# Pool program start-up: order of the constant memsets, their waits and the first layer-norm inverse deviations

A Trainium2 kernel in raw Bass, reviewed for correctness before it was run.

## The reference

~~~python
import numpy as np
import jax
import jax.numpy as jnp
def _softmax(x, axis=-1):
    return jax.nn.softmax(x, axis=axis)
def _gelu(x):
    return jax.nn.gelu(x, approximate=True)
def _silu(x):
    return jax.nn.silu(x)
def _sigmoid(x):
    return jax.nn.sigmoid(x)
def _layernorm(x, axis=-1, eps=1e-05):
    m = jnp.mean(x, axis=axis, keepdims=True)
    v = jnp.var(x, axis=axis, keepdims=True)
    return (x - m) / jnp.sqrt(v + eps)
def _scatter_add(tgt, idx, src, axis=0):
    return tgt.at[idx].add(src)
def _segment_sum(src, seg, n):
    return jax.ops.segment_sum(src, seg, n)
kernel_name = 'mk_sandwich_d1_jaxref_r8_7b3f67'
def setup_inputs(seed: int=0):
    np.random.seed(seed)
    _w = jnp.asarray
    def _L0_attn_setup():
        import jax, jax.numpy as jnp
        import numpy as np
        B, S, D, H, HD = (2, 256, 128, 16, 64)
        key = jax.random.key(seed)
        ks = jax.random.split(key, 5)
        sc = 1.0 / np.sqrt(D)
        return {'x': jax.random.normal(ks[0], (B, S, D), jnp.float32), 'Wq': jax.random.normal(ks[1], (D, H, HD), jnp.float32) * sc, 'bq': jnp.zeros((H, HD), jnp.float32), 'Wk': jax.random.normal(ks[2], (D, H, HD), jnp.float32) * sc, 'bk': jnp.zeros((H, HD), jnp.float32), 'Wv': jax.random.normal(ks[3], (D, H, HD), jnp.float32) * sc, 'bv': jnp.zeros((H, HD), jnp.float32), 'Wo': jax.random.normal(ks[4], (H, HD, D), jnp.float32) * (1.0 / np.sqrt(H * HD)), 'bo': jnp.zeros((D,), jnp.float32)}
    _L0_attn_in = _L0_attn_setup()
    def _L0_ffn_setup():
        import jax, jax.numpy as jnp
        import numpy as np
        D_MODEL, D_FF, RANK = (128, 512, 32)
        B, S = (4, 512)
        key = jax.random.key(seed)
        ks = jax.random.split(key, 7)
        return {'x': jax.random.normal(ks[0], (B, S, D_MODEL), dtype=jnp.float32), 'U1': jax.random.normal(ks[1], (D_MODEL, RANK), dtype=jnp.float32) * 0.02, 'V1': jax.random.normal(ks[2], (RANK, D_FF), dtype=jnp.float32) * 0.02, 'b1': jnp.zeros((D_FF,), dtype=jnp.float32), 'U2': jax.random.normal(ks[3], (D_FF, RANK), dtype=jnp.float32) * 0.02, 'V2': jax.random.normal(ks[4], (RANK, D_MODEL), dtype=jnp.float32) * 0.02, 'b2': jnp.zeros((D_MODEL,), dtype=jnp.float32)}
    _L0_ffn_in = _L0_ffn_setup()
    _d = {'L0_attn_x': _L0_attn_in['x'], 'L0_attn_Wq': _L0_attn_in['Wq'], 'L0_attn_bq': _L0_attn_in['bq'], 'L0_attn_Wk': _L0_attn_in['Wk'], 'L0_attn_bk': _L0_attn_in['bk'], 'L0_attn_Wv': _L0_attn_in['Wv'], 'L0_attn_bv': _L0_attn_in['bv'], 'L0_attn_Wo': _L0_attn_in['Wo'], 'L0_attn_bo': _L0_attn_in['bo'], 'L0_ffn_U1': _L0_ffn_in['U1'], 'L0_ffn_V1': _L0_ffn_in['V1'], 'L0_ffn_b1': _L0_ffn_in['b1'], 'L0_ffn_U2': _L0_ffn_in['U2'], 'L0_ffn_V2': _L0_ffn_in['V2'], 'L0_ffn_b2': _L0_ffn_in['b2']}
    _x0 = _d['L0_attn_x']
    _d['L0_attn_x'] = jax.random.normal(jax.random.fold_in(jax.random.key(seed), 1), (2, 2048, 128), dtype=_x0.dtype)
    del _x0
    return _d
def reference(L0_attn_x, L0_attn_Wq, L0_attn_bq, L0_attn_Wk, L0_attn_bk, L0_attn_Wv, L0_attn_bv, L0_attn_Wo, L0_attn_bo, L0_ffn_U1, L0_ffn_V1, L0_ffn_b1, L0_ffn_U2, L0_ffn_V2, L0_ffn_b2):
    def _L0_attn_ref(x, Wq, bq, Wk, bk, Wv, bv, Wo, bo):
        import jax, jax.numpy as jnp
        import numpy as np
        B, S, D, H, HD = (2, 256, 128, 16, 64)
        q = jnp.einsum('bsd,dhk->bshk', x, Wq) + bq
        k = jnp.einsum('bsd,dhk->bshk', x, Wk) + bk
        v = jnp.einsum('bsd,dhk->bshk', x, Wv) + bv
        depth = q.shape[-1]
        q = q / jnp.sqrt(jnp.asarray(depth, q.dtype))
        attn = jnp.einsum('bqhd,bkhd->bhqk', q, k)
        attn = jax.nn.softmax(attn, axis=-1)
        out = jnp.einsum('bhqk,bkhd->bqhd', attn, v)
        return jnp.einsum('bqhd,hdm->bqm', out, Wo) + bo
    def _L0_ffn_ref(x, U1, V1, b1, U2, V2, b2):
        import jax, jax.numpy as jnp
        import numpy as np
        D_MODEL, D_FF, RANK = (128, 512, 32)
        B, S = (4, 512)
        P = jnp.einsum('bsd,dr->bsr', x, U1)
        H = jax.nn.gelu(jnp.einsum('bsr,rf->bsf', P, V1) + b1)
        Q = jnp.einsum('bsf,fr->bsr', H, U2)
        return jnp.einsum('bsr,rd->bsd', Q, V2) + b2
    x = L0_attn_x
    x = x + _layernorm(_L0_attn_ref(_layernorm(x, axis=-1), L0_attn_Wq, L0_attn_bq, L0_attn_Wk, L0_attn_bk, L0_attn_Wv, L0_attn_bv, L0_attn_Wo, L0_attn_bo), axis=-1)
    x = x + _layernorm(_L0_ffn_ref(_layernorm(x, axis=-1), L0_ffn_U1, L0_ffn_V1, L0_ffn_b1, L0_ffn_U2, L0_ffn_V2, L0_ffn_b2), axis=-1)
    return x
_drawn_inputs = setup_inputs
def setup_inputs(seed=0):
    import zlib
    import numpy as np
    out = dict(_drawn_inputs(seed))
    spreads = {'L0_attn_bq': (0.0, 0.269),
     'L0_attn_bk': (0.0, 0.8),
     'L0_attn_bv': (0.0, 0.1),
     'L0_attn_bo': (0.0, 0.1),
     'L0_ffn_b1': (0.0, 0.408),
     'L0_ffn_b2': (0.0, 0.1)}
    factors = {'L0_ffn_U1': 8.0, 'L0_ffn_V1': 8.0, 'L0_ffn_U2': 3.36, 'L0_ffn_V2': 2.795}
    for name, (base, spread) in spreads.items():
        noise = np.random.default_rng([zlib.crc32(name.encode()), seed]).standard_normal(out[name].shape)
        drawn = base * np.exp(spread * noise) if base else spread * noise
        out[name] = jnp.asarray(drawn.astype(out[name].dtype))
    for name, factor in factors.items():
        out[name] = (out[name] * factor).astype(out[name].dtype)
    return out
~~~

## The kernel before

This version failed with a data race:

~~~text
RaceCondition: Serialization hazard (Pool instruction with Q7 core 4 writing SBUF partitions 64-79 then Pool instruction with Q7 core 0 writing SBUF partitions 64-79): the earlier instruction is Pool instruction #14 and engine Pool is only synchronized with Pool instructions through #13 when the current instruction issues; two Q7 cores both reading, or both writing, the same 16 SBUF partitions at the same time can corrupt data and hang the Pool engine (seen on trn2 hardware). Make the Pool engine wait for the earlier instruction's completion before it issues the current one.
Earlier instruction:
I-968 :  PL TensorTensor wait:S[eps_added]>=2 out=[dt.float32@ln_rstd_set+4:[[12, 128], [1, 4]]] in=[dt.float32@ln_var_set+4:[[12, 128], [1, 4]], dt.float32@minus_half_set:[[4, 128], [1, 4]]] op=AluOpType.pow  update:S[rstd_done]++1
Current instruction:
I-970 :  PL Memset out=[dt.float32@one_row_set+8192:[[128, 1], [1, 128]]] mode=Const constant=1065353216  update:S[const_ready]++1
~~~

Parts that the change does not touch are left out, as marked.

~~~python
import concourse.bass as bass
from concourse import mybir
from contextlib import ExitStack
F32 = mybir.dt.float32
F32R = mybir.dt.float32r
ALU = mybir.AluOpType
ACT = mybir.ActivationFunctionType
AX = mybir.AxisListType
P = 128
B, S, D = 2, 2048, 128
H, HD = 16, 64
FF, RANK = 512, 32
EPS = 1e-5
PAIRS = H // 2
T = S // P
CH = 512
NC = S // CH
TC = CH // P
SCALE = float(HD) ** -0.5
UNITS = PAIRS * B
CHUNKS = UNITS * NC
STEPS = CHUNKS * T
DOUBLES = STEPS // 2
PER_CHUNK = T // 2
RING = 6
Q_RING = 4
M_RING = 3
LEAD = 20
DVE_TILES = [0, 1, 4, 7, 10, 13]
POOL_TILES = [t for t in range(T) if t not in DVE_TILES]
DVE_ADDS, POOL_ADDS = len(DVE_TILES) - 1, len(POOL_TILES) - 1
K_AT = {(0, 0): 0, (0, 3): 1, (1, 0): 2, (1, 3): 3}
V_AT = {(2, 0): 0, (2, 3): 1, (3, 0): 2, (3, 3): 3}
SUM_AT, L_AT, DENOM_OUT_AT, RECIP_AT, NEG_MAX_AT, NORM_AT, Y_AT = 1, 2, 3, 5, 5, 6, 7
Q_AT, M_AT = 4, 6
WEIGHTS_AT = 1
NG = B * NC
FFN_BASE = [488, 492, 496, 500, 504, 508, 512, 515]
NORM1, X1, NORM2 = 0, 1, 2
FFN_PE = dict(xT=7, p=9, h0=11, h1=12, h2=13, h3=14, q=16, z=18)
LOW, NORM3, OUT = 5, 9, 10
END_SUM, END_L, END_WO, END_Y = DOUBLES, DOUBLES + 1, DOUBLES + 2, DOUBLES + 2
LAST = FFN_BASE[-1] + OUT + 1
FREE_AT = (STEPS - LEAD) // 2
SPLIT = 3 * RANK
# ... lines 46 to 57 left out
FFN_BANK = ffn_banks()
def build(nc, x, Wq, bq, Wk, bk, Wv, bv, Wo, bo, U1, V1, b1, U2, V2, b2, out):
# ... lines 60 to 69 left out
    with ctx:
        def sb(name, shape, dt=F32):
            return ctx.enter_context(nc.sbuf_tensor(name, shape, dt))
        ident = sb("ident", [P, P])
        ones = sb("ones", [P, HD])
        one_row = sb("one_row", [P, P], F32R)
        m_rows = sb("m_rows", [P, M_RING, CH], F32R)
        xnT = sb("xnT", [P, B * S])
        y_acc = sb("y_acc", [P, B * T, D])
# ... lines 79 to 93 left out
        denom = sb("denom", [P, CH])
        denom_col = sb("denom_col", [P, CH // HD])
        o_sb = sb("o_sb", [P, CH])
        max_part = sb("max_part", [P, 2, 2, TC, NC])
# ... lines 98 to 117 left out
        denom_dram = nc.dram_tensor("denom_scratch", (2, CH), F32, kind="Internal").ap()
        def psum(name, shape):
            return ctx.enter_context(nc.psum_tensor(name, shape, F32))
# ... lines 121 to 124 left out
        bank = {"s00": score_ps[0][:, 0, :], "s01": score_ps[0][:, 1, :], "s10": score_ps[1][:, 0, :],
                "s11": score_ps[1][:, 1, :], "x0": max_ps[:, 0, :], "x1": max_ps[:, 1, :],
                "o": o_ps[:], "misc": misc_ps[:]}
        names = """half_ready ident_ready const_ready x_in0 x_in1 x_late0 x_late1 eps_added stats_done mv_done rstd_done xn_done
            xnT_ps_ready xnT_done y_init w_in0 w_in1 k_ps q_ps v_ps m_ps k_hi_done q_hi_done k_evac q_evac k_split q_split v_done
            m_evac m_dma0 m_dma1 m_dma2 score_ready exp_done pv_done dve_sum_done pool_sum_done sum_all_done denom_ps_ready
            denom_copied col_dma recip_done scratch_dma denom_dma o_copied o_norm_done wo_ps_ready y_done max_ready max_done
            neg_max_done""".split()
        s = {n: ctx.enter_context(nc.semaphore(n)) for n in names}
# ... lines 134 to 137 left out
        W_DMA_N = 7 * 16
        f_names = """v1_high v1_split f_low f_ep1 f_ep2 f_ep3 ffn_w_in g_in0 g_in1 f_st1 f_mv1 f_rs1 f_yn f_x1 f_st2 f_mv2 f_rs2 f_xn f_xT_ps f_xT f_p_ps f_p
            f_h_ps f_h f_q_ps f_q f_z_ps f_z f_st3 f_mv3 f_rs3 f_zn f_out out_dma0 out_dma1""".split()
        f = {n: ctx.enter_context(nc.semaphore(n)) for n in f_names}
        g_in = [f["g_in0"], f["g_in1"]]
        out_dma = [f["out_dma0"], f["out_dma1"]]
        FFN_W_N = 16 * (3 + 3 + 1 + 1 + FF // P + 1)
# ... lines 145 to 150 left out
        def half(h):
            return slice(h * HD, (h + 1) * HD)
        FIRST_MAX_PS = [max_ps, score_ps[0], score_ps[1]]
        FIRST_XT_BANK = ["s00", "s01"] * 2 + ["o"] * 4
        FIRST_K_BANK = ["s10", "s11", "x0", "x1"]
        FIRST_V_BANK = ["s00", "s01", "s10", "s11"]
        LATE_X_AFTER = {3: 4, 7: 5, 11: 6, 15: 7}
        def max_ps_of(n):
            return FIRST_MAX_PS[n % 3] if n < LEAD else max_ps
        class Pe:
# ... lines 161 to 240 left out
            def scores(self, st):
# ... lines 242 to 259 left out
                for h in range(2):
                    last = nc.tensor.matmul(score_ps[j][:, h, :], one_row[half(h), :], m_rows[half(h), G % M_RING, :],
                                            start=False, stop=True)
                last.then_inc(s["score_ready"], 1)
# ... lines 264 to 275 left out
            def denominators(self, G):
                self.pe.wait_ge(s["sum_all_done"], G + 1)
                ps = self.take("misc", "L", G)
                for h in range(2):
                    last = nc.tensor.matmul(ps[half(h), :], ones[:], sum_all[:, h, :], start=True, stop=True)
                last.then_inc(s["denom_ps_ready"], 1)
            def out_projection(self, G):
# ... lines 283 to 332 left out
        def pe_program(pe):
            me = Pe(pe)
            pe.wait_ge(s["const_ready"], 1)
            for g in range(NC):
                me.transpose_x(g)
# ... lines 338 to 504 left out
            ins.then_inc(mv_sem, 1)
        def normalise(dve, tiles, outs, slot, mv_sem, rstd_sem, out_sem, n):
            dve.wait_ge(mv_sem, n + 1)
            dve.wait_ge(rstd_sem, n + 1)
            for t in range(TC):
                nc.vector.tensor_scalar(outs[t], tiles[t], ln_mv[:, slot, t, 0:1], ln_rstd[:, slot, t:t + 1],
                                        ALU.subtract, ALU.mult).then_inc(out_sem, 1)
        def x_tiles(g):
            return [(xg[:, g % 2] if g < NG - 2 else late_x[g % 2])[:, t, :] for t in range(TC)]
        def dve_x_statistics(dve, g):
            if g < NG - 2:
                dve.wait_ge(x_in[g % 2], 16 * (g // 2 + 1))
            else:
                dve.wait_ge(x_late[g % 2], 16)
            statistics(dve, x_tiles(g), g % 2, s["stats_done"], s["mv_done"], g)
        def dve_x_normalise(dve, g):
            if g >= 2:
                dve.wait_ge(s["xnT_ps_ready"], g - 1)
            normalise(dve, x_tiles(g), [first_xn[:, g % 2, t, :] for t in range(TC)], g % 2,
                      s["mv_done"], s["rstd_done"], s["xn_done"], g)
        def dve_v(dve, u, c, name="misc"):
            dve.wait_ge(s["v_ps"], u * NC + c + 1)
            if u >= 2 and c == 0:
                dve.wait_ge(s["pv_done"], (u - 1) * NC * T)
            nc.vector.tensor_tensor(v_sb[:, u % B, c * TC:(c + 1) * TC, :], bank[name].rearrange("p (t n) -> p t n", t=TC),
                                    b_v[:, u // B % 2, :].unsqueeze(1).to_broadcast([P, TC, P]), ALU.add).then_inc(s["v_done"], 1)
        def dve_max(dve, n):
            G, qt, kc = n // T, n % T // NC, n % NC
            dve.wait_ge(s["max_ready"], n + 1)
            if n % T == 0 and G >= 2:
                dve.wait_ge(s["neg_max_done"], G - 1)
            nc.vector.reduce_max(max_part[:, G % 2, :, qt, kc], max_ps_of(n)[:], AX.X).then_inc(s["max_done"], 1)
        def dve_neg_max(dve, G):
            dve.wait_ge(s["max_done"], (G + 1) * T)
            if G >= 2:
                dve.wait_ge(s["m_ps"], G - 1)
            nc.vector.tensor_reduce(neg_max[:, G % 2, :], max_part[:, G % 2].rearrange("p h q k -> p (h q) k"), AX.X, ALU.max,
                                    negate=True).then_inc(s["neg_max_done"], 1)
        def add_tile(eng, st, tiles, done, total):
            G, kt = st // T, st % T
            k, adds = tiles.index(kt), len(tiles) - 1
            if k == 0:
                return
            eng.wait_ge(s["exp_done"], st + 1)
            if k == 1:
                if G:
                    eng.wait_ge(s["sum_all_done"], G)
                so_far = probs[:, (st - kt + tiles[0]) % RING]
            else:
                eng.wait_ge(done, G * adds + k - 1)
                so_far = total[:]
            eng.tensor_tensor(total[:], so_far, probs[:, st % RING], ALU.add).then_inc(done, 1)
        def dve_sum_all(dve, G):
            dve.wait_ge(s["dve_sum_done"], (G + 1) * DVE_ADDS)
            dve.wait_ge(s["pool_sum_done"], (G + 1) * POOL_ADDS)
            if G:
                dve.wait_ge(s["denom_ps_ready"], G)
            nc.vector.tensor_tensor(sum_all[:], dve_sum[:], pool_sum[:], ALU.add).then_inc(s["sum_all_done"], 1)
        def dve_recip(dve, G):
            dve.wait_ge(s["col_dma"], 32 * (G + 1))
            nc.vector.reciprocal(denom_col[:], denom_col[:]).then_inc(s["recip_done"], 1)
        def dve_norm(dve, G):
            dve.wait_ge(s["denom_dma"], 32 * (G + 1))
            dve.wait_ge(s["o_copied"], G + 1)
            nc.vector.tensor_tensor(o_sb[:], o_sb[:], denom[:], ALU.mult).then_inc(s["o_norm_done"], 1)
        def dve_y(dve, G):
            dve.wait_ge(s["wo_ps_ready"], G + 1)
            if G == 0:
                dve.wait_ge(s["y_init"], 17)
            g = G // NC % B * NC + G % NC
            part = y_acc[:, g * TC:(g + 1) * TC, :]
            nc.vector.tensor_tensor(part, bank["misc"].rearrange("p (t n) -> p t n", t=TC), part, ALU.add).then_inc(s["y_done"], 1)
        def dve_ffn(dve, n):
            def tiles(g):
                x1 = y_acc[:, g * TC:(g + 1) * TC, :]
                return x1, [x1[:, t, :] for t in range(TC)], [z_sb[:, g % 2, t, :] for t in range(TC)]
            for g in ffn_at(n, NORM3):
                x1, x1_t, z_t = tiles(g)
                j = g % 2
                dve.wait_ge(f["f_z_ps"], g + 1)
                if g >= 2:
                    dve.wait_ge(out_dma[j], 16 * (g // 2))
                nc.vector.tensor_tensor(z_sb[:, j], bank[FFN_BANK["z", g]].rearrange("p (t d) -> p t d", t=TC),
                                        b2r[:].unsqueeze(1).to_broadcast([P, TC, D]), ALU.add).then_inc(f["f_z"], 1)
                dve.wait_ge(f["f_z"], g + 1)
                statistics(dve, z_t, 1, f["f_st3"], f["f_mv3"], g)
            for g in ffn_at(n, OUT):
                x1, x1_t, z_t = tiles(g)
                normalise(dve, z_t, z_t, 1, f["f_mv3"], f["f_rs3"], f["f_zn"], g)
                dve.wait_ge(f["f_zn"], TC * (g + 1))
                nc.vector.tensor_tensor(z_sb[:, g % 2], z_sb[:, g % 2], x1, ALU.add).then_inc(f["f_out"], 1)
            for g in ffn_at(n, NORM2):
                x1, x1_t, z_t = tiles(g)
                if g >= 2:
                    dve.wait_ge(f["f_xT_ps"], g - 1)
                normalise(dve, x1_t, [xn[:, g % 2, t, :] for t in range(TC)], 0, f["f_mv2"], f["f_rs2"], f["f_xn"], g)
            for g in ffn_at(n, X1):
                x1, x1_t, z_t = tiles(g)
                normalise(dve, x1_t, x1_t, 2, f["f_mv1"], f["f_rs1"], f["f_yn"], g)
                dve.wait_ge(f["f_yn"], TC * (g + 1))
                dve.wait_ge(g_in[g % 2], 16 * (g // 2 + 1))
                nc.vector.tensor_tensor(x1, x1, xg[:, g % 2], ALU.add).then_inc(f["f_x1"], 1)
                dve.wait_ge(f["f_x1"], g + 1)
                statistics(dve, x1_t, 0, f["f_st2"], f["f_mv2"], g)
            for g in ffn_at(n, NORM1):
                x1, x1_t, z_t = tiles(g)
                dve.wait_ge(s["y_done"], (PAIRS * B - B + g // NC) * NC + g % NC + 1)
                statistics(dve, x1_t, 2, f["f_st1"], f["f_mv1"], g)
        def dve_low(dve, n):
            for g in ffn_at(n, LOW):
                j = g % 2
                if g == 0:
                    dve.wait_ge(f["v1_high"], 1)
                    nc.vector.tensor_tensor(v1_third, v1_f32[2 * RANK:SPLIT], v1_third.bitcast(F32),
                                            ALU.subtract).then_inc(f["v1_split"], 2)
                dve.wait_ge(f["f_p"], g + 1)
                nc.vector.tensor_tensor(pT_low[j], bank[FFN_BANK["p", g]][RANK:2 * RANK, :], pT_low[j].bitcast(F32),
                                        ALU.subtract).then_inc(f["f_low"], 1)
        def dve_program(dve):
            dve_x_statistics(dve, 0)
            for g in range(1, NC):
                dve_x_statistics(dve, g)
                dve_x_normalise(dve, g - 1)
            dve_x_normalise(dve, NC - 1)
            for c in range(NC):
                dve_v(dve, 0, c, FIRST_V_BANK[c])
            for n in range(LEAD):
                dve_max(dve, n)
                if n + 2 in LATE_X_AFTER:
                    dve_x_statistics(dve, LATE_X_AFTER[n + 2])
                if n in LATE_X_AFTER:
                    dve_x_normalise(dve, LATE_X_AFTER[n])
                if n == T - 1:
                    dve_neg_max(dve, 0)
            for n in range(DOUBLES):
                G, u, c, d = n // PER_CHUNK, n // (PER_CHUNK * NC), n // PER_CHUNK % NC, n % PER_CHUNK
                if (c, d) in V_AT and u + 1 < UNITS:
                    dve_v(dve, u + 1, V_AT[c, d])
                dve_low(dve, n)
                if 2 * n + LEAD < STEPS:
                    dve_max(dve, 2 * n + LEAD)
                if d == SUM_AT and G:
                    dve_sum_all(dve, G - 1)
                if d == RECIP_AT and G:
                    dve_recip(dve, G - 1)
                if d == Y_AT and G:
                    dve_y(dve, G - 1)
                if 2 * n + LEAD < STEPS:
                    dve_max(dve, 2 * n + LEAD + 1)
                if d == NEG_MAX_AT and G + 1 < CHUNKS:
                    dve_neg_max(dve, G + 1)
                if d == NORM_AT and G:
                    dve_norm(dve, G - 1)
                for st in (2 * n, 2 * n + 1):
                    if st % T in DVE_TILES:
                        add_tile(dve, st, DVE_TILES, s["dve_sum_done"], dve_sum)
                dve_ffn(dve, n)
            for n in range(DOUBLES, LAST):
                dve_low(dve, n)
                if n == END_SUM:
                    dve_sum_all(dve, CHUNKS - 1)
                if n == END_L:
                    G = CHUNKS - 1
                    dve.wait_ge(s["denom_ps_ready"], G + 1)
                    dve.wait_ge(s["o_norm_done"], G)
                    nc.vector.reciprocal(denom[:], bank["misc"]).then_inc(s["denom_copied"], 1)
                    dve.wait_ge(s["denom_copied"], G + 1)
                    dve.wait_ge(s["pv_done"], STEPS)
                    dve.wait_ge(s["wo_ps_ready"], G)
                    nc.vector.tensor_tensor(o_sb[:], o_ps[:], denom[:], ALU.mult).then_inc(s["o_norm_done"], 1)
                if n == END_Y:
                    dve_y(dve, CHUNKS - 1)
                dve_ffn(dve, n)
        def pool_k(pool, u, c):
            n = u * NC + c
            pool.wait_ge(s["k_evac"], n + 1)
            cols = slice(c * CH, (c + 1) * CH)
            nc.gpsimd.tensor_tensor(k_lo[:, u % B, cols], k_f32[:], k_hi[:, u % B, cols].bitcast(F32), ALU.subtract).then_inc(s["k_split"], 1)
        def pool_q(pool, G):
            pool.wait_ge(s["q_evac"], G + 1)
            nc.gpsimd.tensor_tensor(q_lo[:, G % Q_RING, :], q_f32[:], q_hi[:, G % Q_RING, :].bitcast(F32), ALU.subtract).then_inc(s["q_split"], 1)
        def inverse_deviation(pool, slot, mv_ready, added, rstd_ready, n):
            pool.wait_ge(mv_ready, n + 1)
            nc.gpsimd.tensor_scalar(ln_var[:, slot, :], ln_mv[:, slot, :, 1], EPS, None, ALU.add).then_inc(added, 1)
            pool.wait_ge(added, n + 1)
            nc.gpsimd.tensor_tensor(ln_rstd[:, slot, :], ln_var[:, slot, :], minus_half[:], ALU.pow).then_inc(rstd_ready, 1)
        def pool_ffn(pool, n):
            for g in ffn_at(n, NORM3):
                inverse_deviation(pool, 1, f["f_mv3"], f["f_ep3"], f["f_rs3"], g)
            for g in ffn_at(n, X1):
                inverse_deviation(pool, 0, f["f_mv2"], f["f_ep2"], f["f_rs2"], g)
            for g in ffn_at(n, NORM1):
                inverse_deviation(pool, 2, f["f_mv1"], f["f_ep1"], f["f_rs1"], g)
        def pool_program(pool):
            nc.gpsimd.memset(minus_half[:], -0.5).then_inc(s["half_ready"], 1)
            pool.wait_ge(s["half_ready"], 1)
            nc.gpsimd.memset(ident[:], 0.0).then_inc(s["ident_ready"], 1)
            pool.wait_ge(s["ident_ready"], 1)
            nc.gpsimd.affine_select(out=ident[:], in_=ident[:], compare_op=ALU.not_equal, fill=1.0, base=0,
                                    pattern=[[-1, P]], channel_multiplier=1).then_inc(s["const_ready"], 1)
            def first_rstd(g):
                inverse_deviation(pool, g % 2, s["mv_done"], s["eps_added"], s["rstd_done"], g)
            first_rstd(0)
            nc.gpsimd.memset(ones[:], 1.0).then_inc(s["const_ready"], 1)
            nc.gpsimd.memset(one_row[:].bitcast(F32), 0.0).then_inc(s["const_ready"], 1)
            pool.wait_ge(s["const_ready"], 3)
            first_rstd(1)
            for h in range(2):
                nc.gpsimd.memset(one_row[h * HD:h * HD + 1, :].bitcast(F32), 1.0).then_inc(s["const_ready"], 1)
            first_rstd(2)
            nc.gpsimd.memset(m_rows[:].bitcast(F32), 0.0).then_inc(s["const_ready"], 1)
            first_rstd(3)
            for c in range(NC):
                pool_k(pool, 0, c)
            pool_q(pool, 0)
            pool_q(pool, 1)
            for g in range(NC, NG):
                first_rstd(g)
            for n in range(DOUBLES):
                G, u, c, d = n // PER_CHUNK, n // (PER_CHUNK * NC), n // PER_CHUNK % NC, n % PER_CHUNK
                if (c, d) in K_AT and u + 1 < UNITS:
                    pool_k(pool, u + 1, K_AT[c, d])
                if d == Q_AT and G + 2 < CHUNKS:
                    pool_q(pool, G + 2)
                for st in (2 * n, 2 * n + 1):
                    if st % T in POOL_TILES:
                        add_tile(pool, st, POOL_TILES, s["pool_sum_done"], pool_sum)
                pool_ffn(pool, n)
            for n in range(DOUBLES, LAST):
                pool_ffn(pool, n)
        def sp_weights(sp, i):
            if i >= 2:
                done = (i - 1) * B * NC
                sp.wait_ge(s["k_evac"], done)
                sp.wait_ge(s["q_evac"], done)
                sp.wait_ge(s["v_done"], done)
                sp.wait_ge(s["wo_ps_ready"], done)
            j = i % 2
            for dst, src in ((w_qkv[:, j, 1, :], wk_v[i]), (b_qk[:, j, 1:2], bk_v[i].unsqueeze(1)),
                             (w_qkv[:, j, 0, :], wq_v[i]), (b_qk[:, j, 0:1], bq_v[i].unsqueeze(1)),
                             (w_qkv[:, j, 2, :], wv_v[i]), (b_v[:, j, :], bv_v[i].partition_broadcast(P)),
                             (w_o[:, j, :], wo_v[i])):
                sp.dma_start(dst, src).then_inc(w_in[j], 16)
        def sp_m(sp, G):
            sp.wait_ge(s["m_evac"], G + 1)
            if G == 0:
                sp.wait_ge(s["const_ready"], 6)
            if G >= M_RING:
                sp.wait_ge(s["score_ready"], (G - M_RING + 1) * T)
            j = G % M_RING
            for h in range(2):
                dst = m_rows[h * HD:h * HD + 1, j, :].bitcast(F32).rearrange("o (t n) -> o t n", t=TC)
                sp.dma_start(dst, max_rows[h * TC:(h + 1) * TC, G % 2, :].bitcast(F32)).then_inc(m_dma[j], 16)
        def sp_denom_out(sp, G):
            sp.wait_ge(s["denom_copied"], G + 1)
            for h in range(2):
                sp.dma_start(denom_col[half(h), :], denom[h * HD:h * HD + 1, :]).then_inc(s["col_dma"], 16)
        def sp_denom_back(sp, G):
            sp.wait_ge(s["recip_done"], G + 1)
            sp.dma_start(denom_dram.rearrange("h (p n) -> (h p) n", p=HD), denom_col[:]).then_inc(s["scratch_dma"], 16)
            sp.wait_ge(s["scratch_dma"], 16 * (G + 1))
            for h in range(2):
                sp.dma_start(denom[half(h), :], denom_dram[h].partition_broadcast(HD)).then_inc(s["denom_dma"], 16)
        def sp_ffn_weights(sp):
            thirds = [slice(k * RANK, (k + 1) * RANK) for k in range(3)]
            for k in thirds:
                sp.dma_start(u1[:, k], U1).then_inc(f["ffn_w_in"], 16)
                sp.dma_start(v1_f32[k, :], V1).then_inc(f["ffn_w_in"], 16)
            sp.dma_start(b1c[:], b1.rearrange("(f p) -> p f", p=P), allow_slow_non_contiguous=True).then_inc(f["ffn_w_in"], 16)
            sp.dma_start(u2[:], U2.rearrange("(f p) r -> p f r", p=P)).then_inc(f["ffn_w_in"], 16)
            for k in range(FF // P):
                sp.dma_start(v2[k * RANK:(k + 1) * RANK, :], V2).then_inc(f["ffn_w_in"], 16)
            sp.dma_start(b2r[:], b2.partition_broadcast(P)).then_inc(f["ffn_w_in"], 16)
        def sp_ffn(sp, n):
            for g in ffn_at(n, OUT):
                sp.wait_ge(f["f_out"], g + 1)
                sp.dma_start(out_v[:, g * TC:(g + 1) * TC, :], z_sb[:, g % 2]).then_inc(out_dma[g % 2], 16)
            for g in ffn_at(n, NORM1 - 1):
                if g == 0:
                    sp.wait_ge(s["xn_done"], TC * NG)
                if g >= 2:
                    sp.wait_ge(f["f_x1"], g - 1)
                sp.dma_start(xg[:, g % 2], x_v[:, g * TC:(g + 1) * TC, :]).then_inc(g_in[g % 2], 16)
        def sp_program(sp):
            for g in range(NG - 2):
                if g >= 2:
                    sp.wait_ge(s["xn_done"], TC * (g - 1))
                sp.dma_start(xg[:, g % 2], x_v[:, g * TC:(g + 1) * TC, :]).then_inc(x_in[g % 2], 16)
                if g == 1:
                    sp_weights(sp, 0)
                    for j in range(2):
                        sp.dma_start(late_x[j], x_v[:, (NG - 2 + j) * TC:(NG - 1 + j) * TC, :]).then_inc(x_late[j], 16)
                    sp.dma_start(y_acc[:, 0, :], bo.partition_broadcast(P)).then_inc(s["y_init"], 16)
            sp_m(sp, 0)
            for n in range(DOUBLES):
                G, u, c, d = n // PER_CHUNK, n // (PER_CHUNK * NC), n // PER_CHUNK % NC, n % PER_CHUNK
                if u % B == 0 and c == 1 and d == WEIGHTS_AT and u // B + 1 < PAIRS:
                    sp_weights(sp, u // B + 1)
                if n == DOUBLES - 2 * NC * PER_CHUNK:
                    sp_ffn_weights(sp)
                if d == DENOM_OUT_AT and G:
                    sp_denom_out(sp, G - 1)
                if d == RECIP_AT and G:
                    sp_denom_back(sp, G - 1)
                if d == M_AT and G + 1 < CHUNKS:
                    sp_m(sp, G + 1)
                sp_ffn(sp, n)
            for n in range(DOUBLES, LAST):
                sp_ffn(sp, n)
            for j in range(2):
                sp.wait_ge(out_dma[j], 16 * (NG // 2))
        block = ctx.enter_context(nc.Block())
        @block.sync
        def _(sp):
            sp_program(sp)
        @block.gpsimd
        def _(pool):
            pool_program(pool)
        @block.scalar
        def _(act):
            act_program(act)
        @block.vector
        def _(dve):
            dve_program(dve)
        @block.tensor
        def _(pe):
            pe_program(pe)
_INS = ['L0_attn_x', 'L0_attn_Wq', 'L0_attn_bq', 'L0_attn_Wk', 'L0_attn_bk', 'L0_attn_Wv', 'L0_attn_bv',
        'L0_attn_Wo', 'L0_attn_bo', 'L0_ffn_U1', 'L0_ffn_V1', 'L0_ffn_b1', 'L0_ffn_U2', 'L0_ffn_V2', 'L0_ffn_b2']
def kernel(**inputs):
    import numpy as _np
    import concourse.bacc as _bacc
    from concourse import mybir as _mybir
    from concourse.bass_utils import run_bass_kernel_spmd as _run
    nc = _bacc.Bacc("TRN2", target_bir_lowering=False, num_devices=1)
    arrays, args = {}, []
    for name in _INS:
        a = _np.ascontiguousarray(inputs[name])
        arrays[f"in_{name}"] = a
        args.append(nc.dram_tensor(f"in_{name}", a.shape, _mybir.dt.from_np(a.dtype), kind="ExternalInput").ap())
    x = arrays["in_L0_attn_x"]
    args.append(nc.dram_tensor("block_out", x.shape, _mybir.dt.from_np(x.dtype), kind="ExternalOutput").ap())
    build(nc, *args)
    return _run(nc, [arrays], core_ids=[0]).results[0]["block_out"]
~~~

## The change

The Pool engine now builds every constant (`ident`, `one_row`, `ones` and the zeroed `m_rows`) before it takes up the first layer-norm groups. The two single-row memsets of `one_row`, at partitions 0 and 64, each get a wait on `const_ready` before and after. No Pool instruction is then still running when a different Q7 core touches the same 16 partitions. The four inverse deviations of the first batch follow in a plain loop.

~~~diff
--- before.py
+++ after.py
@@ -701,20 +701,19 @@
             nc.gpsimd.memset(ident[:], 0.0).then_inc(s["ident_ready"], 1)
             pool.wait_ge(s["ident_ready"], 1)
             nc.gpsimd.affine_select(out=ident[:], in_=ident[:], compare_op=ALU.not_equal, fill=1.0, base=0,
                                     pattern=[[-1, P]], channel_multiplier=1).then_inc(s["const_ready"], 1)
+            nc.gpsimd.memset(one_row[:].bitcast(F32), 0.0).then_inc(s["const_ready"], 1)
+            nc.gpsimd.memset(ones[:], 1.0).then_inc(s["const_ready"], 1)
+            pool.wait_ge(s["const_ready"], 3)
+            for h in range(2):
+                nc.gpsimd.memset(one_row[h * HD:h * HD + 1, :].bitcast(F32), 1.0).then_inc(s["const_ready"], 1)
+                pool.wait_ge(s["const_ready"], 4 + h)
+            nc.gpsimd.memset(m_rows[:].bitcast(F32), 0.0).then_inc(s["const_ready"], 1)
             def first_rstd(g):
                 inverse_deviation(pool, g % 2, s["mv_done"], s["eps_added"], s["rstd_done"], g)
-            first_rstd(0)
-            nc.gpsimd.memset(ones[:], 1.0).then_inc(s["const_ready"], 1)
-            nc.gpsimd.memset(one_row[:].bitcast(F32), 0.0).then_inc(s["const_ready"], 1)
-            pool.wait_ge(s["const_ready"], 3)
-            first_rstd(1)
-            for h in range(2):
-                nc.gpsimd.memset(one_row[h * HD:h * HD + 1, :].bitcast(F32), 1.0).then_inc(s["const_ready"], 1)
-            first_rstd(2)
-            nc.gpsimd.memset(m_rows[:].bitcast(F32), 0.0).then_inc(s["const_ready"], 1)
-            first_rstd(3)
+            for g in range(NC):
+                first_rstd(g)
             for c in range(NC):
                 pool_k(pool, 0, c)
             pool_q(pool, 0)
             pool_q(pool, 1)
~~~

## The check

The check is the build for the chip, then a run in the instruction-level simulator with its race detector on. The run must end, and the outputs must be finite and agree with the reference within bounds. The ways it can end:

A. it passes
B. a data race: two accesses to the same memory (SBUF, PSUM or DRAM) that nothing orders, a PSUM bank conflict among them
C. a semaphore race: a wait that different increments can meet, or an increment or clear that is not ordered with a wait and can change what the wait sees
D. deadlock or hang: instructions wait on each other for ever, whether the build finds the cycle, the simulator stops, or the run times out
E. NaN or inf turns up in an output or on the way
F. wrong values: finite, but they differ from the reference by more than the check allows
G. a read of memory that was never written or still holds another tile's data, or an access out of bounds
H. the build refuses the kernel: no space, an operand or instruction that the hardware rules do not allow, or a check of the builder such as low-precision accumulation
I. the chip stops the program with an error

## The review, before the run

**The reported hazard.** The memset of `one_row[64:65]` runs on Q7 core 0 but writes partitions 64-79, which core 4 serves in a 128-partition instruction. The Trainium skill's GPSIMD page says consecutive Pool instructions do not synchronise the cores with each other, so waits are needed on both sides.
- The increments of `const_ready` are now: affine_select 1, `one_row` zero 2, `ones` 3, row 0 4, row 64 5, `m_rows` 6.
- `pool.wait_ge(s["const_ready"], 3)` drains everything before row 0.
- `pool.wait_ge(s["const_ready"], 4 + h)` drains row 0 before row 64, and row 64 before the `m_rows` memset.
- Every other Pool operand shown spans 128 partitions from 0, so the core mapping agrees. This hazard is closed.

**Other users of `const_ready`.**
- PE waits for 1, which is still `ident`. The next increment follows with no wait between, but it comes from the same in-order engine.
- SP waits for 6 before its first `m_rows` DMA. The total is still six, so `one_row`, `ones` and `m_rows` are ordered before PE through that DMA.
- Swapping increments 2 and 3 affects no wait shown.

**First deviations.**
- `minus_half` is covered by `half_ready`.
- TS(2) reuses `ln_var` slot 0. It waits `mv_done` 3, which DVE raises after normalise(0), and normalise(0) waited `rstd_done` 1. Safe.
- The memsets wait on no other engine, so running them first cannot block.

**DMA rings.**
- `m_rows` reuse is held by `score_ready >= (G - M_RING + 1) * T`.
- `denom_col` is held by `col_dma`, `recip_done` and `scratch_dma`, and the `col_dma` wait covers both DMAs. Safe as far as shown.

**Tile sums on DVE: the place of least trust.** The earlier run stopped at the start-up hazard, so it is no evidence about the steady loop.

The constants are T = 16, PER_CHUNK = 8, `DVE_TILES = [0, 1, 4, 7, 10, 13]` and SUM_AT = 1. Take n = 8, where G = 1 and d = 0:
- `if d == SUM_AT and G: dve_sum_all(dve, G - 1)` does not fire, because d is 0.
- The tile loop visits st = 16 and 17. For st = 16, k = 0 and `add_tile` returns.
- For st = 17, kt = 1, so `tiles.index(kt)` is 1. The k == 1 branch issues `eng.wait_ge(s["sum_all_done"], G)`, a wait for 1.
- The only increment of `sum_all_done` shown is in `dve_sum_all`. Its first call, for chunk 0, is made at n = 9 on the same DVE queue, behind this wait.

DVE therefore waits on an instruction later in its own stream, and no other engine shown can release it. PE's `denominators` waits on the same semaphore. Pool's k == 1 add (kt = 3) waits for it too, so the other engines also come to rest.

The wait itself is legitimate: the add overwrites `dve_sum`, which `sum_all` of chunk 0 has not yet read. Dropping it would turn the hang into wrong sums. The schedule is at fault. Either the sum can be issued at d = 0, before the tile adds, or DVE's second tile can be at least 2. Pool has no such cycle, because its second tile is 3, at d = 1, and another engine provides the sum.

In chunk 0 the `if G:` guard skips the wait. n = 0 to 7 therefore run, and `neg_max` at d = 5 finds its 32 maxima (20 + 12).

**Numerics and memory.** All of `one_row` and `m_rows` is zeroed before the rows are set, so the K = 64 matmuls read no unwritten bytes. Nothing here suggests NaN. The main alternative is a race in the omitted PE or ACT prologue, met before n = 8.

Chances: A 4%, B 9%, C 3%, D 78%, E 1%, F 2%, G 1%, H 1%, I 1%.

Forecast: D

## The result

The version deadlocked.

~~~text
DeadlockException: Deadlock detected!
simulate(): machine quiescent with 8 timeline(s) still parked — deadlock:
  core 0 I-1046: parked on SemWait { wait: SyncWait { sync_type: semaphore, id: 137, ant_name: Some("sum_all_done"), wait_mode: sem_ge_imm, wait_value: Some(1), wait_reg: None }, receive_overhead_ns: 35 }
  core 0 I-1048: parked on DeviceAcquire { device: Engine { engine: Pool, component: WAIT_STAGE }, role: OTHER, parts: DeviceParts { mask: 65535, mode: 0 } }
  core 0 I-13713: parked on SemWait { wait: SyncWait { sync_type: semaphore, id: 149, ant_name: Some("max_done"), wait_mode: sem_ge_imm, wait_value: Some(39), wait_reg: None }, receive_overhead_ns: 12 }
  core 0 I-3211: parked on SemWait { wait: SyncWait { sync_type: semaphore, id: 132, ant_name: Some("score_ready"), wait_mode: sem_ge_imm, wait_value: Some(21), wait_reg: None }, receive_overhead_ns: 4 }
  core 0 I-8726: parked on SemWait { wait: SyncWait { sync_type: semaphore, id: 137, ant_name: Some("sum_all_done"), wait_mode: sem_ge_imm, wait_value: Some(1), wait_reg: None }, receive_overhead_ns: 7 }
  core 0 I-8728: parked on DeviceAcquire { device: Engine { engine: DVE, component: WAIT_STAGE }, role: OTHER, parts: DeviceParts { mask: 65535, mode: 0 } }
  core 0 I-8730: parked on DeviceAcquire { device: Engine { engine: DVE, component: WAIT_STAGE }, role: OTHER, parts: DeviceParts { mask: 65535, mode: 0 } }
  core 0 I-87: parked on SemWait { wait: SyncWait { sync_type: semaphore, id: 139, ant_name: Some("denom_copied"), wait_mode: sem_ge_imm, wait_value: Some(1), wait_reg: None }, receive_overhead_ns: 0 }
  Core 0: DVE waits for an instruction of its own.
  Core 0: DVE is stuck at I-8726 (TensorTensor, kernel.py:556): sum_all_done (Sem137) is 0 and must be >= 1. DVE I-8731 (TensorTensor, kernel.py:562) would add 1, but comes 3 instructions after this wait, on the same engine; 63 more instructions would add to it.
  Core 0: ACT is stuck at I-3211 (EventSemaphore, just before kernel.py:423): score_ready (Sem132) is 20 and must be >= 21. PE I-13736 (Matmult, kernel.py:261) would add 1, but comes 19 instructions after I-13713, where PE is stuck; 1003 more instructions would add to it.
  Core 0: PE is stuck at I-13713 (EventSemaphore, just before kernel.py:234): max_done (Sem149) is 38 and must be >= 39. DVE I-8728 (TensorReduce, kernel.py:536) would add 1, but comes 1 instruction after I-8726, where DVE is stuck; 985 more instructions would add to it.
[cut]
~~~

## The repair

A later version passed the same check. Against the failing version:

~~~diff
--- before.py
+++ after.py
@@ -82,20 +82,20 @@
         w_o = sb("w_o", [P, 2, D])
         k_hi = sb("k_hi", [P, 2, S], F32R)
         k_lo = sb("k_lo", [P, 2, S], F32R)
         q_hi = sb("q_hi", [P, Q_RING, CH], F32R)
         q_lo = sb("q_lo", [P, Q_RING, CH], F32R)
         v_sb = sb("v_sb", [P, 2, T, P])
         k_f32 = sb("k_f32", [P, CH])
         q_f32 = sb("q_f32", [P, CH])
         probs = sb("probs", [P, RING, 2, CH])
-        dve_sum = sb("dve_sum", [P, 2, CH])
-        pool_sum = sb("pool_sum", [P, 2, CH])
+        dve_sum = sb("dve_sum", [P, 2, 2, CH])
+        pool_sum = sb("pool_sum", [P, 2, 2, CH])
         sum_all = sb("sum_all", [P, 2, CH])
         denom = sb("denom", [P, CH])
         denom_col = sb("denom_col", [P, CH // HD])
         o_sb = sb("o_sb", [P, CH])
         max_part = sb("max_part", [P, 2, 2, TC, NC])
         neg_max = sb("neg_max", [P, 2, 2 * TC])
         max_rows = sb("max_rows", [2 * TC, 2, P], F32R)
         ln_stats = sb("ln_stats", [P, 3, TC, 6])
         ln_mv = sb("ln_mv", [P, 3, TC, 2])
@@ -541,31 +541,31 @@
             nc.vector.tensor_reduce(neg_max[:, G % 2, :], max_part[:, G % 2].rearrange("p h q k -> p (h q) k"), AX.X, ALU.max,
                                     negate=True).then_inc(s["neg_max_done"], 1)
         def add_tile(eng, st, tiles, done, total):
             G, kt = st // T, st % T
             k, adds = tiles.index(kt), len(tiles) - 1
             if k == 0:
                 return
             eng.wait_ge(s["exp_done"], st + 1)
             if k == 1:
-                if G:
-                    eng.wait_ge(s["sum_all_done"], G)
+                if G >= 2:
+                    eng.wait_ge(s["sum_all_done"], G - 1)
                 so_far = probs[:, (st - kt + tiles[0]) % RING]
             else:
                 eng.wait_ge(done, G * adds + k - 1)
-                so_far = total[:]
-            eng.tensor_tensor(total[:], so_far, probs[:, st % RING], ALU.add).then_inc(done, 1)
+                so_far = total[:, G % 2]
+            eng.tensor_tensor(total[:, G % 2], so_far, probs[:, st % RING], ALU.add).then_inc(done, 1)
         def dve_sum_all(dve, G):
             dve.wait_ge(s["dve_sum_done"], (G + 1) * DVE_ADDS)
             dve.wait_ge(s["pool_sum_done"], (G + 1) * POOL_ADDS)
             if G:
                 dve.wait_ge(s["denom_ps_ready"], G)
-            nc.vector.tensor_tensor(sum_all[:], dve_sum[:], pool_sum[:], ALU.add).then_inc(s["sum_all_done"], 1)
+            nc.vector.tensor_tensor(sum_all[:], dve_sum[:, G % 2], pool_sum[:, G % 2], ALU.add).then_inc(s["sum_all_done"], 1)
         def dve_recip(dve, G):
             dve.wait_ge(s["col_dma"], 32 * (G + 1))
             nc.vector.reciprocal(denom_col[:], denom_col[:]).then_inc(s["recip_done"], 1)
         def dve_norm(dve, G):
             dve.wait_ge(s["denom_dma"], 32 * (G + 1))
             dve.wait_ge(s["o_copied"], G + 1)
             nc.vector.tensor_tensor(o_sb[:], o_sb[:], denom[:], ALU.mult).then_inc(s["o_norm_done"], 1)
         def dve_y(dve, G):
             dve.wait_ge(s["wo_ps_ready"], G + 1)
@@ -634,27 +634,27 @@
                     dve_x_statistics(dve, LATE_X_AFTER[n + 2])
                 if n in LATE_X_AFTER:
                     dve_x_normalise(dve, LATE_X_AFTER[n])
                 if n == T - 1:
                     dve_neg_max(dve, 0)
             for n in range(DOUBLES):
                 G, u, c, d = n // PER_CHUNK, n // (PER_CHUNK * NC), n // PER_CHUNK % NC, n % PER_CHUNK
                 if (c, d) in V_AT and u + 1 < UNITS:
                     dve_v(dve, u + 1, V_AT[c, d])
+                if d == Y_AT and G:
+                    dve_y(dve, G - 1)
                 dve_low(dve, n)
                 if 2 * n + LEAD < STEPS:
                     dve_max(dve, 2 * n + LEAD)
                 if d == SUM_AT and G:
                     dve_sum_all(dve, G - 1)
                 if d == RECIP_AT and G:
                     dve_recip(dve, G - 1)
-                if d == Y_AT and G:
-                    dve_y(dve, G - 1)
                 if 2 * n + LEAD < STEPS:
                     dve_max(dve, 2 * n + LEAD + 1)
                 if d == NEG_MAX_AT and G + 1 < CHUNKS:
                     dve_neg_max(dve, G + 1)
                 if d == NORM_AT and G:
                     dve_norm(dve, G - 1)
                 for st in (2 * n, 2 * n + 1):
                     if st % T in DVE_TILES:
                         add_tile(dve, st, DVE_TILES, s["dve_sum_done"], dve_sum)
~~~

## Which parts matter

Each of these was run through the same check:

- only the part of the repair at lines 91 to 92 (from `dve_sum = sb("dve_sum", [P, 2, CH])`) of the failing version: was refused by the build ("AssertionError: tensor_tensor free size mismatch: AP[0] has 2048 elements per partition, AP[1] has 1024 elements per partition /   line 819, in build: @block.gpsimd /   line 821, in _: pool_program(pool)")
- only the part of the repair at lines 550 to 551 (from `if G:`) of the failing version: failed with a data race ("RaceCondition: Single-core race (core 0) / READ(dve_sum) without proper synchronization with prior op WRITE(dve_sum) which is DVE instruction #146, but this READ is only synchronized with DVE instructions through #145. / Prior Instruction I-8724 : DVE TensorTensor wait:S[exp_done]>=18 out=[dt.float32@dve_sum_set:[[1024, 128], [1, 1024]]] in=[dt.float32@probs_set+4096:[[6144, 128], [1, 1024]], dt.float32@probs_set+5120:[[6144, 128], [1, 1024]]] op=AluOpType.add  update:S[dve_sum_done]++1")
- only the part of the repair at lines 555 to 556 (from `so_far = total[:]`) of the failing version: was refused by the build ("AssertionError: tensor_tensor free size mismatch: AP[0] has 512 elements per partition, AP[1] has 1024 elements per partition /   line 819, in build: @block.gpsimd /   line 821, in _: pool_program(pool)")
- only the part of the repair at lines 562 to 562 (from `nc.vector.tensor_tensor(sum_all[:], dve_sum[:], pool_sum[:], ALU.add).`) of the failing version: was refused by the build ("AssertionError: tensor_tensor free size mismatch: AP[0] has 1024 elements per partition, AP[1] has 512 elements per partition /   line 825, in build: @block.vector /   line 827, in _: dve_program(dve)")
- the repair without its part at lines 91 to 92 (from `dve_sum = sb("dve_sum", [P, 2, CH])`) of the failing version: was refused by the build ("AssertionError: tensor_tensor free size mismatch: AP[0] has 512 elements per partition, AP[1] has 1024 elements per partition /   line 819, in build: @block.gpsimd /   line 821, in _: pool_program(pool)")
- the repair without its part at lines 555 to 556 (from `so_far = total[:]`) of the failing version: was refused by the build ("AssertionError: tensor_tensor free size mismatch: AP[0] has 2048 elements per partition, AP[1] has 1024 elements per partition /   line 819, in build: @block.gpsimd /   line 821, in _: pool_program(pool)")

## Why

**The fault.** A DVE instruction waits for an increment that the same queue makes only later. The lines are in `add_tile`, in its `k == 1` branch:

`if G:` / `eng.wait_ge(s["sum_all_done"], G)`

and in `dve_program`, which calls `dve_sum_all(dve, G - 1)` at `d == SUM_AT`, where SUM_AT is 1. The change did not touch these lines. The version before it stopped at the start-up hazard, so its run says nothing about them.

**Code order on DVE.** DVE_TILES is `[0, 1, 4, 7, 10, 13]`, T is 16 and PER_CHUNK is 8.
- The trip n = 8 has G = 1 and d = 0. It issues `dve_max` for 36 and 37, which brings `max_done` to 38. It then runs `add_tile` for st = 16, which returns because k is 0, and for st = 17, where k is 1. That add waits for `sum_all_done` >= 1.
- The trip n = 9 has d = 1. It issues `dve_max` for 38, then `dve_sum_all(dve, 0)`, the first instruction that increments `sum_all_done`.

The wait stands ahead of the increment in one in-order queue. The tool says the same: I-8726 (kernel.py:556) needs `sum_all_done` >= 1, and I-8731 (kernel.py:562), which would add it, "comes 3 instructions after this wait, on the same engine".

**The other engines.** PE needs `max_done` >= 39 and has 38; the missing one is the reduction of trip n = 9. ACT needs a score that PE would issue later. An add in the same k == 1 branch is also parked on `sum_all_done` >= 1: I-1046, where the next instruction is held at Pool's wait stage. By the code, this is Pool's tile 3, st = 19. All of these follow from DVE.

**What the repair does.** `dve_sum` and `pool_sum` get a second slot, chosen by `G % 2`. The wait becomes `if G >= 2:` with `G - 1`. For chunk G the add of trip 8G now waits for the sum of chunk G - 2, which DVE issues in trip 8G - 7, earlier in the queue. The sum of chunk G - 1 reads the other slot, so the add does not overwrite it.

**What the runs of parts decide.**
- The guard alone (lines 550 to 551) passed the deadlock and failed with a data race. The write it names waits for `exp_done` >= 18 and reads `probs_set+4096` and `+5120`, ring slots 4 and 5, which is st = 17. It overwrites chunk 0's sum before `dve_sum_all(dve, 0)` reads it. That sum waits for five increments, and this write is the sixth. The old wait therefore protected real data, and loosening it alone is no cure.
- Lines 91 to 92, 555 to 556 and 562, each alone, were refused for mismatched sizes. So was the repair without 91 to 92, and without 555 to 556. The second slot and its indexing must change together.

By the code, the guard together with the second slot removes the cause and does not merely silence the check; the two without the move of `dve_y` are not run.

**Unrelated to this deadlock.** The repair also moves `dve_y` to the head of the trip. It is first called at d = 7 with G = 1, n = 15, which this run never reached. The repair without the move is not run, so whether the move prevents a later fault is not settled. The repair without lines 550 to 551, and without line 562, are not run either.

## On a chip

It would hang a chip as well: the Trainium skill ("PSUM — Partial Sum Buffer") states that VectorE's queue is strict FIFO, and by the code shown every increment of `sum_all_done` stands behind the wait. No run on a chip is shown.

## The review in hindsight

The review forecast D and named the same wait and the same missing increment that the tool reports. The deciding step was to place both calls in trips: "For st = 17, kt = 1, so `tiles.index(kt)` is 1", against a first `dve_sum_all` "made at n = 9 on the same DVE queue, behind this wait". It got there by refusing to take the earlier stop at start-up as evidence about the steady loop.

It also judged rightly that the wait guards data. The guard changed alone gave a data race between the write of `dve_sum` and the read of the sum. The review had put this as wrong sums; the checker met it first as a race.

Its two proposed cures, the sum at d = 0 or a second DVE tile of at least 2, are not run. The repair took a third way, a second slot for the running sums.

## What to carry to other kernels

When a program waits for a semaphore that only the same engine increments, place both calls in trip numbers of that engine's own loop and check that the increment comes first. A run that stopped at start-up is no evidence about later trips. When such a wait protects a buffer from being overwritten, check what else protects the data before loosening it, such as a second slot: here the looser guard alone turned the deadlock into a data race.
